# Overlapping two transfers with other phases in the GNN kernel: the last x2 store of the counting phase, and the W2 load for the second GAT layer

A Trainium2 kernel in raw Bass, reviewed for correctness before it was run.

## The reference

~~~python
import numpy as np
import jax
import jax.numpy as jnp
def _softmax(x, axis=-1):
    return jax.nn.softmax(x, axis=axis)
def _gelu(x):
    return jax.nn.gelu(x, approximate=True)
def _silu(x):
    return jax.nn.silu(x)
def _sigmoid(x):
    return jax.nn.sigmoid(x)
def _layernorm(x, axis=-1, eps=1e-05):
    m = jnp.mean(x, axis=axis, keepdims=True)
    v = jnp.var(x, axis=axis, keepdims=True)
    return (x - m) / jnp.sqrt(v + eps)
def _scatter_add(tgt, idx, src, axis=0):
    return tgt.at[idx].add(src)
def _segment_sum(src, seg, n):
    return jax.ops.segment_sum(src, seg, n)
kernel_name = 'mk_gnn_preln_d2_gnn_r8_d5b516'
def setup_inputs(seed: int=0):
    np.random.seed(seed)
    _w = jnp.asarray
    def _rec_inputs():
        import jax
        import jax.numpy as jnp
        _gk = jax.random.key(seed)
        x = -0.0001126 + 1 * jax.random.normal(jax.random.fold_in(_gk, 1), (1250, 768), jnp.float32)
        _s = jax.random.randint(jax.random.fold_in(_gk, 2), (10000,), 0, 1250, jnp.int32)
        _d = jax.random.randint(jax.random.fold_in(_gk, 3), (10000,), 0, 1250, jnp.int32)
        _loop = jnp.arange(1250, dtype=jnp.int32)
        src = jnp.concatenate([_s, _d, _loop])
        dst = jnp.concatenate([_d, _s, _loop])
        _o = jnp.argsort(dst, stable=True)
        src = src[_o]
        dst = dst[_o]
        edge_type_3 = jax.random.randint(jax.random.fold_in(_gk, 12), (21250,), 0, 3, jnp.int32)
        node_type_3 = jax.random.randint(jax.random.fold_in(_gk, 13), (1250,), 0, 3, jnp.int32)
        return (x, src, dst, edge_type_3, node_type_3)
    x, src, dst, edge_type_3, node_type_3 = _rec_inputs()
    def _L0_gnn_setup():
        import jax, jax.numpy as jnp
        import numpy as np
        N = 1250
        E = 20000
        D = 768
        H1, C1 = (4, 192)
        H2, C2 = (2, 96)
        EPS = 1e-05
        NEG_SLOPE = 0.2
        def layer_norm(x, g, b):
            mu = x.mean(-1, keepdims=True)
            var = ((x - mu) ** 2).mean(-1, keepdims=True)
            return (x - mu) * jax.lax.rsqrt(var + EPS) * g + b
        def gat_conv(x, src, dst, W, a_src, a_dst, bias, H, C, n):
            h = (x @ W).reshape(n, H, C)
            s_src = (h * a_src).sum(-1)
            s_dst = (h * a_dst).sum(-1)
            e = jax.nn.leaky_relu(s_src[src] + s_dst[dst], NEG_SLOPE)
            emax = jax.ops.segment_max(e, dst, num_segments=n)
            ee = jnp.exp(e - emax[dst])
            denom = jax.ops.segment_sum(ee, dst, num_segments=n)
            alpha = ee / denom[dst]
            out = jax.ops.segment_sum(alpha[:, :, None] * h[src], dst, num_segments=n)
            return out.reshape(n, H * C) + bias
        key = jax.random.key(seed)
        ks = jax.random.split(key, 16)
        sd = 1.0 / np.sqrt(D)
        inp = {'x': jax.random.normal(ks[0], (N, D), jnp.float32), 'edge_index': jax.random.randint(ks[1], (2, E), 0, N, jnp.int64), 'norm_g': jnp.ones((D,), jnp.float32), 'norm_b': jnp.zeros((D,), jnp.float32), 'W1': jax.random.normal(ks[2], (D, H1 * C1), jnp.float32) * sd, 'a_src1': jax.random.normal(ks[3], (H1, C1), jnp.float32) * sd, 'a_dst1': jax.random.normal(ks[4], (H1, C1), jnp.float32) * sd, 'b1': jnp.zeros((H1 * C1,), jnp.float32), 'W2': jax.random.normal(ks[5], (H1 * C1, H2 * C2), jnp.float32) * sd, 'a_src2': jax.random.normal(ks[6], (H2, C2), jnp.float32) * sd, 'a_dst2': jax.random.normal(ks[7], (H2, C2), jnp.float32) * sd, 'b2': jnp.zeros((H2 * C2,), jnp.float32), 'Wu': jax.random.normal(ks[8], (D + H2 * C2, D), jnp.float32) / np.sqrt(D + H2 * C2), 'bu': jnp.zeros((D,), jnp.float32)}
        return inp
    _L0_gnn_all = _L0_gnn_setup()
    _L0_gnn_in = {k: v for k, v in _L0_gnn_all.items() if k in ('norm_g', 'norm_b', 'W1', 'a_src1', 'a_dst1', 'b1', 'W2', 'a_src2', 'a_dst2', 'b2', 'Wu', 'bu')}
    del _L0_gnn_all
    def _L1_gnn_setup():
        import jax, jax.numpy as jnp
        import numpy as np
        NUM_NODES = 1250
        NUM_EDGES = 20000
        IN_CH = 768
        TYPE_DIM = 128
        HID = 768
        OUT = 768
        NUM_REL = 3
        NUM_NODE_TYPE = 3
        def _glorot(key, shape):
            fan_in, fan_out = (shape[-2], shape[-1])
            lim = (6.0 / (fan_in + fan_out)) ** 0.5
            return jax.random.uniform(key, shape, jnp.float32, -lim, lim)
        def rgcn_conv(h, src, dst, edge_type, w_rel, w_root, bias):
            num_nodes = h.shape[0]
            xw = jnp.einsum('nd,rde->rne', h, w_rel)
            msg = xw[edge_type, src]
            onehot = jax.nn.one_hot(edge_type, NUM_REL, dtype=h.dtype)
            count = jax.ops.segment_sum(onehot, dst, num_segments=num_nodes)
            inv = jnp.where(count > 0, 1.0 / jnp.maximum(count, 1.0), 0.0)
            msg = msg * inv[dst, edge_type][:, None]
            agg = jax.ops.segment_sum(msg, dst, num_segments=num_nodes)
            return agg + h @ w_root + bias
        key = jax.random.key(seed)
        ks = jax.random.split(key, 16)
        d1 = IN_CH + TYPE_DIM
        inp = {'x': jax.random.normal(ks[0], (NUM_NODES, IN_CH), jnp.float32), 'node_type': jax.random.randint(ks[1], (NUM_NODES,), 0, NUM_NODE_TYPE, jnp.int32), 'edge_index': jax.random.randint(ks[2], (2, NUM_EDGES), 0, NUM_NODES, jnp.int32), 'edge_type': jax.random.randint(ks[3], (NUM_EDGES,), 0, NUM_REL, jnp.int32), 'node_emb': jax.random.normal(ks[4], (NUM_NODE_TYPE, TYPE_DIM), jnp.float32), 'w_rel1': _glorot(ks[5], (NUM_REL, d1, d1)), 'w_root1': _glorot(ks[6], (d1, d1)), 'b1': jnp.zeros((d1,), jnp.float32), 'w_rel2': _glorot(ks[7], (NUM_REL, d1, HID)), 'w_root2': _glorot(ks[8], (d1, HID)), 'b2': jnp.zeros((HID,), jnp.float32), 'w_rel3': _glorot(ks[9], (NUM_REL, HID, OUT)), 'w_root3': _glorot(ks[10], (HID, OUT)), 'b3': jnp.zeros((OUT,), jnp.float32)}
        return inp
    _L1_gnn_all = _L1_gnn_setup()
    _L1_gnn_in = {k: v for k, v in _L1_gnn_all.items() if k in ('node_emb', 'w_rel1', 'w_root1', 'b1', 'w_rel2', 'w_root2', 'b2', 'w_rel3', 'w_root3', 'b3')}
    del _L1_gnn_all
    return {'x': x, 'src': src, 'dst': dst, 'edge_type_3': edge_type_3, 'node_type_3': node_type_3, 'L0_gnn_norm_g': _L0_gnn_in['norm_g'], 'L0_gnn_norm_b': _L0_gnn_in['norm_b'], 'L0_gnn_W1': _L0_gnn_in['W1'], 'L0_gnn_a_src1': _L0_gnn_in['a_src1'], 'L0_gnn_a_dst1': _L0_gnn_in['a_dst1'], 'L0_gnn_b1': _L0_gnn_in['b1'], 'L0_gnn_W2': _L0_gnn_in['W2'], 'L0_gnn_a_src2': _L0_gnn_in['a_src2'], 'L0_gnn_a_dst2': _L0_gnn_in['a_dst2'], 'L0_gnn_b2': _L0_gnn_in['b2'], 'L0_gnn_Wu': _L0_gnn_in['Wu'], 'L0_gnn_bu': _L0_gnn_in['bu'], 'L1_gnn_node_emb': _L1_gnn_in['node_emb'], 'L1_gnn_w_rel1': _L1_gnn_in['w_rel1'], 'L1_gnn_w_root1': _L1_gnn_in['w_root1'], 'L1_gnn_b1': _L1_gnn_in['b1'], 'L1_gnn_w_rel2': _L1_gnn_in['w_rel2'], 'L1_gnn_w_root2': _L1_gnn_in['w_root2'], 'L1_gnn_b2': _L1_gnn_in['b2'], 'L1_gnn_w_rel3': _L1_gnn_in['w_rel3'], 'L1_gnn_w_root3': _L1_gnn_in['w_root3'], 'L1_gnn_b3': _L1_gnn_in['b3']}
def reference(x, src, dst, edge_type_3, node_type_3, L0_gnn_norm_g, L0_gnn_norm_b, L0_gnn_W1, L0_gnn_a_src1, L0_gnn_a_dst1, L0_gnn_b1, L0_gnn_W2, L0_gnn_a_src2, L0_gnn_a_dst2, L0_gnn_b2, L0_gnn_Wu, L0_gnn_bu, L1_gnn_node_emb, L1_gnn_w_rel1, L1_gnn_w_root1, L1_gnn_b1, L1_gnn_w_rel2, L1_gnn_w_root2, L1_gnn_b2, L1_gnn_w_rel3, L1_gnn_w_root3, L1_gnn_b3):
    import jax
    import jax.numpy as jnp
    def _L0_gnn_ref(x, edge_index, norm_g, norm_b, W1, a_src1, a_dst1, b1, W2, a_src2, a_dst2, b2, Wu, bu):
        import jax, jax.numpy as jnp
        import numpy as np
        N = 1250
        E = 20000
        D = 768
        H1, C1 = (4, 192)
        H2, C2 = (2, 96)
        EPS = 1e-05
        NEG_SLOPE = 0.2
        def layer_norm(x, g, b):
            mu = x.mean(-1, keepdims=True)
            var = ((x - mu) ** 2).mean(-1, keepdims=True)
            return (x - mu) * jax.lax.rsqrt(var + EPS) * g + b
        def gat_conv(x, src, dst, W, a_src, a_dst, bias, H, C, n):
            h = (x @ W).reshape(n, H, C)
            s_src = (h * a_src).sum(-1)
            s_dst = (h * a_dst).sum(-1)
            e = jax.nn.leaky_relu(s_src[src] + s_dst[dst], NEG_SLOPE)
            emax = jax.ops.segment_max(e, dst, num_segments=n)
            ee = jnp.exp(e - emax[dst])
            denom = jax.ops.segment_sum(ee, dst, num_segments=n)
            alpha = ee / denom[dst]
            out = jax.ops.segment_sum(alpha[:, :, None] * h[src], dst, num_segments=n)
            return out.reshape(n, H * C) + bias
        loops = jnp.arange(N, dtype=edge_index.dtype)
        src = jnp.concatenate([edge_index[0], loops])
        dst = jnp.concatenate([edge_index[1], loops])
        x_norm = layer_norm(x, norm_g, norm_b)
        out1 = gat_conv(x_norm, src, dst, W1, a_src1, a_dst1, b1, H1, C1, N)
        out2 = gat_conv(out1, src, dst, W2, a_src2, a_dst2, b2, H2, C2, N)
        combined = jnp.concatenate([x, out2], axis=-1)
        return combined @ Wu + bu
    def _L1_gnn_ref(x, node_type, edge_index, edge_type, node_emb, w_rel1, w_root1, b1, w_rel2, w_root2, b2, w_rel3, w_root3, b3):
        import jax, jax.numpy as jnp
        import numpy as np
        NUM_NODES = 1250
        NUM_EDGES = 20000
        IN_CH = 768
        TYPE_DIM = 128
        HID = 768
        OUT = 768
        NUM_REL = 3
        NUM_NODE_TYPE = 3
        def _glorot(key, shape):
            fan_in, fan_out = (shape[-2], shape[-1])
            lim = (6.0 / (fan_in + fan_out)) ** 0.5
            return jax.random.uniform(key, shape, jnp.float32, -lim, lim)
        def rgcn_conv(h, src, dst, edge_type, w_rel, w_root, bias):
            num_nodes = h.shape[0]
            xw = jnp.einsum('nd,rde->rne', h, w_rel)
            msg = xw[edge_type, src]
            onehot = jax.nn.one_hot(edge_type, NUM_REL, dtype=h.dtype)
            count = jax.ops.segment_sum(onehot, dst, num_segments=num_nodes)
            inv = jnp.where(count > 0, 1.0 / jnp.maximum(count, 1.0), 0.0)
            msg = msg * inv[dst, edge_type][:, None]
            agg = jax.ops.segment_sum(msg, dst, num_segments=num_nodes)
            return agg + h @ w_root + bias
        src, dst = (edge_index[0], edge_index[1])
        h = jnp.concatenate([x, node_emb[node_type]], axis=-1)
        h = jax.nn.relu(rgcn_conv(h, src, dst, edge_type, w_rel1, w_root1, b1))
        h = jax.nn.relu(rgcn_conv(h, src, dst, edge_type, w_rel2, w_root2, b2))
        h = jax.nn.relu(rgcn_conv(h, src, dst, edge_type, w_rel3, w_root3, b3))
        return h
    edge_index = jnp.stack([src, dst])
    h = jnp.maximum(_layernorm(x, axis=-1), 0.0)
    x = x + _L0_gnn_ref(h, edge_index, L0_gnn_norm_g, L0_gnn_norm_b, L0_gnn_W1, L0_gnn_a_src1, L0_gnn_a_dst1, L0_gnn_b1, L0_gnn_W2, L0_gnn_a_src2, L0_gnn_a_dst2, L0_gnn_b2, L0_gnn_Wu, L0_gnn_bu)
    h = jnp.maximum(_layernorm(x, axis=-1), 0.0)
    x = x + _L1_gnn_ref(h, node_type_3, edge_index, edge_type_3, L1_gnn_node_emb, L1_gnn_w_rel1, L1_gnn_w_root1, L1_gnn_b1, L1_gnn_w_rel2, L1_gnn_w_root2, L1_gnn_b2, L1_gnn_w_rel3, L1_gnn_w_root3, L1_gnn_b3)
    return x
_drawn_inputs = setup_inputs
def setup_inputs(seed=0):
    import zlib
    import numpy as np
    out = dict(_drawn_inputs(seed))
    spreads = {'L0_gnn_norm_g': (1.0, 0.6),
     'L0_gnn_norm_b': (0.0, 0.1),
     'L0_gnn_b1': (0.0, 0.1),
     'L0_gnn_b2': (0.0, 0.1),
     'L0_gnn_bu': (0.0, 0.1),
     'L1_gnn_b1': (0.0, 0.1),
     'L1_gnn_b2': (0.0, 0.1),
     'L1_gnn_b3': (0.0, 0.1)}
    factors = {'L0_gnn_a_src1': 4.204, 'L0_gnn_a_dst1': 8.0, 'L0_gnn_a_src2': 8.0, 'L0_gnn_a_dst2': 8.0}
    for name, (base, spread) in spreads.items():
        noise = np.random.default_rng([zlib.crc32(name.encode()), seed]).standard_normal(out[name].shape)
        drawn = base * np.exp(spread * noise) if base else spread * noise
        out[name] = jnp.asarray(drawn.astype(out[name].dtype))
    for name, factor in factors.items():
        out[name] = (out[name] * factor).astype(out[name].dtype)
    return out
~~~

## The kernel before

This version passed the check below.

Parts that the change does not touch are left out, as marked.

~~~python
from contextlib import ExitStack
import concourse.bass as bass
from concourse import mybir
ALU = mybir.AluOpType
ACT = mybir.ActivationFunctionType
AX = mybir.AxisListType
F32 = mybir.dt.float32
F32R = mybir.dt.float32r
BF16 = mybir.dt.bfloat16
I16 = mybir.dt.int16
I32 = mybir.dt.int32
P = 128
EPS = 1e-5
SLOPE = 0.2
NEG = -1e30
TYPE_STEP = 4096
GROUP = 32
def ds(start, size):
    return bass.ds(start, size)
def gnn_kernel(nc, A, out):
    N, D = A["x"].shape
    E = A["src"].shape[0]
    R, D1 = A["w_all1"].shape[0] - 1, A["w_all1"].shape[1]
    TD = A["L1_gnn_node_emb"].shape[1]
    H1, C1 = A["L0_gnn_a_src1"].shape
    H2, C2 = A["L0_gnn_a_src2"].shape
    T = -(-N // P)
    NP = T * P
    LAST = N - (T - 1) * P
    DK = D // P
    ET = -(-E // P)
    EA, EB = P * P, ET - P
    EFULL = E // P - P
    NG = NP // GROUP
    GC = R * GROUP
    QG = P // GROUP
    SB = 512 // GC
    assert SB * 2 >= T and D % P == 0 and T % 2 == 0 and EFULL >= 0
    root = ExitStack()
    def sb(ctx, name, shape, dt):
        return ctx.enter_context(nc.sbuf_tensor(name, shape, dt))
    def pb(ctx, name, shape, dt=F32):
        return ctx.enter_context(nc.psum_tensor(name, shape, dt))
    def sem(ctx, name):
        return ctx.enter_context(nc.semaphore(name))
    counts_dram = nc.dram_tensor("counts_scratch", [R, T, P, T * P], F32, kind="Internal").ap()
    x2_dram = nc.dram_tensor("x2_scratch", [NP, D], F32, kind="Internal").ap()
    uvrow_dram = [nc.dram_tensor(f"uvrow_scratch{i}", [2 * H * T, P], F32, kind="Internal").ap()
                  for i, H in enumerate((H1, H2))]
    with root:
        ident = sb(root, "ident", [P, P], F32)
# ... lines 52 to 54 left out
        x2_st = sb(root, "x2_bn", [P, T, 2, 6], F32)
        s_xin, s_wu2, s_kept = (sem(root, n) for n in ("x2_part_in", "wu2_in", "x2_stored"))
        h1e = acc[:].rearrange("p t d -> p (t d)")[:, 0:T * H1 * (C1 + 1)].rearrange(
            "p (t h c) -> p t h c", t=T, h=H1)
        gat = ExitStack()
        with gat:
            C0 = sb(gat, "C0", [P, T, NP], F32)
            sc1 = sb(gat, "scores1", [P, 2, H1, T], F32)
            with ExitStack() as first:
                x = sb(first, "x", [P, T, D], F32)
                w1 = sb(first, "w1", [P, DK, D], F32)
                wu = sb(first, "wu", [P, DK, D], F32)
                gb = sb(first, "norm_gb", [P, 2, DK], F32)
                eps = sb(first, "eps", [P, 1], F32)
                x_mv = sb(first, "x_mean_var", [P, 5, T], F32)
                s_xpad, s_x, s_w, s_gb = (sem(first, n) for n in ("x_padded", "x_in", "w_in", "gb_in"))
                with ExitStack() as ctx:
                    count_edges(nc, A, ctx, sb, pb, sem, ident, inv_g, C0, acc, counts_dram, x2_dram, locals())
                with ExitStack() as ctx:
                    norm_and_project(nc, A, ctx, sb, pb, sem, ident, inv_g, inv, h1e, sc1, locals())
            neg = sb(gat, "neg", [P, T, NP], BF16)
            out1 = sb(gat, "out1", [P, T, D], F32)
            with ExitStack() as ctx:
                gat_attention(nc, A, ctx, sb, pb, sem, ident, C0, neg, h1e, out1, H1, C1, "1",
                              uvrow_dram[0], sc1, True, locals())
            h2e = sb(gat, "h2e", [P, T, H2, C2 + 1], F32)
            sc2 = sb(gat, "scores2", [P, 2, H2, T], F32)
            wu_a = sb(gat, "wu_a", [P, D], F32)
            wu_b = sb(gat, "wu_b", [H2 * C2 - P + 1, D], F32)
            with ExitStack() as ctx:
                project2(nc, A, ctx, sb, pb, sem, ident, out1, h2e, sc2, locals())
            out2 = out1[:, :, 0:H2 * C2]
            with ExitStack() as ctx:
                gat_attention(nc, A, ctx, sb, pb, sem, ident, C0, neg, h2e, out2, H2, C2, "2",
                              uvrow_dram[1], sc2, False, locals())
            with ExitStack() as ctx:
                update_x(nc, A, ctx, sb, pb, sem, ident, out2, x2_dram, locals())
        with ExitStack() as ctx:
            rgcn(nc, A, ctx, sb, pb, sem, ident, inv, x2_dram, counts_dram, out, locals())
def count_edges(nc, A, ctx, sb, pb, sem, ident, inv_g, C0, acc, counts_dram, x2_dram, dims):
    T, NP, ET, EA, EB, EFULL = (dims[k] for k in ("T", "NP", "ET", "EA", "EB", "EFULL"))
    NG, GC, QG, SB, R, E = (dims[k] for k in ("NG", "GC", "QG", "SB", "R", "E"))
    STEP = 6
    VISITS = -(-ET // STEP)
    COUNT_BITS = VISITS.bit_length()
    RANGE_BITS = ET.bit_length() + COUNT_BITS
    INVERSE = (1 << 16) // STEP + 1
    assert all(x * INVERSE >> 16 == x // STEP for x in range(ET + STEP))
    PAIR = 2 * QG
# ... lines 104 to 107 left out
    D, DK = dims["D"], dims["DK"]
    HALF = D // 2
# ... lines 110 to 131 left out
    stage = [sb(ctx, f"count_stage{i}", [P, R, T, P], F32R) for i in range(2)]
    zero_b = sb(ctx, "zero_b", [P, 512], BF16)
    cnt_ps = [[pb(ctx, f"cnt_ps{i}{b}", [P, 512]) for b in range(2)] for i in range(2)]
    misc = pb(ctx, "misc_ps", [P, 512])
    deg = pb(ctx, "deg_ps", [P, 512])
    y = pb(ctx, "y_ps", [P, 2, 512])
    s_pad, s_load, s_edge_f, s_const = (sem(ctx, n) for n in ("pad_set", "edges_in", "edges_conv", "consts"))
    s_tr, s_cols, s_dve, s_bc, s_pre, s_row, s_table = (sem(ctx, n) for n in (
        "edges_turned", "cols_ready", "dve_step", "span_bc", "visits_summed", "row_ready", "table_ready"))
    s_free, s_hot, s_group, s_copied = (sem(ctx, n) for n in ("slot_free", "hot_ready", "group_done", "group_copied"))
    s_inv, s_c0 = (sem(ctx, n) for n in ("inv_done", "c0_tile_done"))
    s_out = [sem(ctx, f"counts_stored{i}") for i in range(2)]
    s_spanb = sem(ctx, "span_copied")
    s_st, s_agg, s_sd, s_inv_sd, s_aff = (sem(ctx, n) for n in (
        "x_statistics", "x_aggregated", "x_sd", "x_1_over_sd", "x_affine"))
    s_h, s_turn, s_hT, s_y, s_yc, s_x2, s_kept = (sem(ctx, n) for n in (
        "h_ready", "h_turned", "hT_ready", "y_done", "y_copied", "x2_summed", "x2_part_stored"))
    def ranges(eng):
        def read(g):
            word = eng.value_load(table[0:1, ds(g, 1)], min_val=0, max_val=(NG * VISITS << RANGE_BITS) - 1)
            return (word % (1 << RANGE_BITS) // (1 << COUNT_BITS), word % (1 << COUNT_BITS),
                    word // (1 << RANGE_BITS))
        return read
    with nc.Block() as block:
        @block.sync
        def _(sp):
            sp.wait_ge(s_pad, 1)
            for i, name in enumerate(("src", "dst", "edge_type_3")):
                a = A[name]
                sp.dma_start(raw[:, i, 0, :], a[0:EA].rearrange("(j p) -> j p", p=P)).then_inc(s_load, 16)
                if EFULL:
                    sp.dma_start(raw[0:EFULL, i, 1, :],
                                 a[EA:EA + EFULL * P].rearrange("(j p) -> j p", p=P)).then_inc(s_load, 16)
                if EB > EFULL:
                    rest = E - EA - EFULL * P
                    sp.dma_start(raw[EFULL:EB, i, 1, 0:rest],
                                 a[EA + EFULL * P:E].rearrange("(j p) -> j p", j=1)).then_inc(s_load, 16)
            w1, gb, LAST = (dims[k] for k in ("w1", "gb", "LAST"))
            sp.wait_ge(s_xpad, 1)
            sp.dma_start(x[:, 0:T - 1, :], A["x"][0:(T - 1) * P].rearrange("(t p) d -> p t d", p=P)).then_inc(s_x, 16)
            sp.dma_start(x[0:LAST, T - 1, :], A["x"][(T - 1) * P:]).then_inc(s_x, 16)
            sp.dma_start(wu[:], A["L0_gnn_Wu"][0:D].rearrange("(k p) n -> p k n", p=P)).then_inc(s_w, 16)
            with nc.allow_non_contiguous_dma(reason="two vectors of one column per feature tile"):
                sp.dma_start(gb[:, 0, :], A["L0_gnn_norm_g"].rearrange("(k p) -> p k", p=P)).then_inc(s_gb, 16)
                sp.dma_start(gb[:, 1, :], A["L0_gnn_norm_b"].rearrange("(k p) -> p k", p=P)).then_inc(s_gb, 16)
            sp.dma_start(w1[:], A["L0_gnn_W1"].rearrange("(k p) n -> p k n", p=P)).then_inc(s_gb, 16)
            for half in range(2):
                sp.sem_inc(s_out[half], 16 * R)
            with sp.Fori(0, T // 2) as t2:
                for half in range(2):
                    sp.wait_ge(s_copied, PAIR * t2 + QG * (half + 1) + 2)
                    for r in range(R):
                        sp.dma_start(counts_dram[r, ds(2 * t2 + half, 1)].rearrange("o p n -> (o p) n"),
                                     stage[half][:, r].rearrange("p t d -> p (t d)").bitcast(F32)).then_inc(s_out[half], 16)
                    sp.wait_ge(s_x2, 2 * t2 + half + 1)
                    sp.dma_start(x2_dram[ds((2 * t2 + half) * P, P), :], x2).then_inc(s_kept, 16)
            for half in range(2):
                sp.wait_ge(s_out[half], 16 * R * (T // 2 + 1))
            sp.wait_ge(s_kept, 16 * (T + 1))
        @block.gpsimd
        def _(pool):
            pool.memset(dims["x"][:, T - 1, :], 0.0).then_inc(dims["s_xpad"], 1)
            pool.memset(ones[:], 1.0).then_inc(s_const, 1)
            pool.memset(eps[:], EPS).then_inc(s_const, 1)
            pool.memset(zero_b[:], 0.0).then_inc(s_const, 1)
            pool.iota(iota_src[:], [[1, NP]], base=0, channel_multiplier=0,
                      allow_small_or_imprecise_dtypes=True).then_inc(s_const, 1)
            pool.iota(iota_key[:].rearrange("p (g r i) -> p g r i", g=NG, r=R),
                      [[GROUP, NG], [TYPE_STEP, R], [1, GROUP]], base=0, channel_multiplier=0,
                      allow_small_or_imprecise_dtypes=True).then_inc(s_const, 1)
            pool.iota(jcol[:], [[1, ET]], base=0, channel_multiplier=0,
                      allow_small_or_imprecise_dtypes=True).then_inc(s_const, 1)
            pool.iota(gcol[:], [[GROUP - 1, 2]], base=0, channel_multiplier=GROUP,
                      allow_small_or_imprecise_dtypes=True).then_inc(s_const, 1)
# ... lines 206 to 211 left out
            with pool.Fori(0, T // 2) as t2:
                for half in range(2):
# ... lines 214 to 222 left out
                    pool.tensor_tensor(diag, diag, ident[:], ALU.add).then_inc(s_c0, 1)
                    pool.wait_ge(s_yc, t + 2)
                    pool.tensor_tensor(x2, x2, x[:, ds(t, 1), :].rearrange("p o d -> p (o d)"),
                                       ALU.add).then_inc(s_x2, 1)
        N_CONST = 9
        @block.vector
        def _(dve):
# ... lines 230 to 248 left out
            last.then_inc(s_spanb, 1)
            dve.wait_ge(s_tr, 1)
            nc.vector.tensor_copy(src_col[:], misc[:, 0:2 * P])
            nc.vector.tensor_copy(ones_b[:], ones[:, 0:1])
# ... lines 253 to 302 left out
            nc.vector.tensor_tensor(table[:], shifted[:], spans_i[:, 0:NG], ALU.bitwise_or).then_inc(s_table, 1)
            dve.wait_ge(s_x, 32)
            for t in range(T):
                for c in range(2):
# ... lines 307 to 337 left out
        def _(act):
# ... lines 339 to 344 left out
            with act.Fori(0, T // 2) as t2:
                for q in range(PAIR):
                    half, part = q // QG, q % QG
                    t = 2 * t2 + half
                    if part == 0:
                        nc.scalar.activation(h, x[:, ds(t, 1), :].rearrange("p o d -> p (o d)"), ACT.Relu,
                                             bias=x_mv[:, 4, ds(t, 1)], scale=x_mv[:, 3, ds(t, 1)]).then_inc(s_h, 1)
                    act.wait_ge(s_group, PAIR * t2 + q + 1)
                    if part == 0:
# ... lines 354 to 362 left out
                    if part == 0:
                        act.wait_ge(s_turn, t + 1)
                        nc.scalar.copy(hT[:, 0:4 * P], misc[:])
                        nc.scalar.copy(hT[:, 4 * P:6 * P].rearrange("p (k n) -> p k n", k=2),
                                       y[:, :, HALF:HALF + P]).then_inc(s_hT, 1)
                    if part == QG - 1:
                        act.wait_ge(s_y, t + 1)
                        act.wait_ge(s_kept, 16 * (t + 1))
                        nc.scalar.copy(x2.rearrange("p (c n) -> p c n", c=2), y[:, :, 0:HALF]).then_inc(s_yc, 1)
        @block.tensor
        def _(pe):
            pe.wait_ge(s_edge_f, 1)
            pe.wait_ge(s_const, N_CONST)
            for half in range(2):
                nc.tensor.transpose(misc[:, half * P:(half + 1) * P], edges[:, 0, half], ident[:])
                last = nc.tensor.transpose(misc[:, (2 + half) * P:(3 + half) * P], key[:, half], ident[:])
            last.then_inc(s_tr, 1)
            pe.wait_ge(s_spanb, 1)
            for m in range(2):
# ... lines 382 to 397 left out
            with pe.Fori(0, T) as t:
                for q in range(QG):
# ... lines 400 to 418 left out
                    if q == 0:
                        pe.wait_ge(s_h, t + 1)
                        pe.wait_ge(s_yc, t + 1)
                        for k in range(DK):
                            to = misc[:, k * P:(k + 1) * P] if k < 4 else y[:, k - 4, HALF:HALF + P]
                            last = nc.tensor.transpose(to, h[:, k * P:(k + 1) * P], ident[:])
                        last.then_inc(s_turn, 1)
                    else:
                        pe.wait_ge(s_hT, t + 1)
                        pe.wait_ge(s_w, 16)
                        for k in (2 * q - 2, 2 * q - 1):
                            for c in range(2):
# ... lines 431 to 433 left out
                        if q == QG - 1:
                            last.then_inc(s_y, 1)
def norm_and_project(nc, A, ctx, sb, pb, sem, ident, inv_g, inv, h1e, sc1, dims):
    T, D, DK, H1, C1, R, QG = (dims[k] for k in ("T", "D", "DK", "H1", "C1", "R", "QG"))
    HALF = D // 2
    HH = H1 // 2
# ... lines 440 to 443 left out
    xhat = [sb(ctx, f"xhat{i}", [P, D], F32) for i in range(2)]
    xT = [sb(ctx, f"xT{i}", [P, DK, P], F32) for i in range(2)]
    st = sb(ctx, "bn", [P, 2, 2, 6], F32)
    mv = sb(ctx, "mean_var", [P, 2, 4], F32)
# ... lines 448 to 450 left out
    s_ab, s_prod, s_seen, s_score = (sem(ctx, n) for n in ("a1_in", "h1_a_done", "steps_seen", "scores_done"))
    s_d, s_var, s_sd, s_h, s_xhat = (sem(ctx, n) for n in ("dve_step", "var_ready", "sd_ready", "h_again", "xhat_ready"))
    s_turn, s_xT, s_h1p, s_h1 = (sem(ctx, n) for n in ("xhat_turned", "xT_ready", "h1_done", "h1_copied"))
    s_ones = sem(ctx, "h1_ones")
    with nc.Block() as block:
        @block.sync
        def _(sp):
            for i, name in enumerate(("src", "dst")):
                sp.dma_start(a_bc[:, i].rearrange("p h c -> p (h c)"),
                             A[f"L0_gnn_a_{name}1"].rearrange("(a h) c -> a (h c)", a=1)
                             .to_broadcast([P, H1 * C1])).then_inc(s_ab, 16)
            for q in range(QG):
                for r in range(R):
                    sp.dma_start(inv[q * GROUP:(q + 1) * GROUP, r, :],
                                 inv_g[r * GROUP:(r + 1) * GROUP, q, :]).then_inc(s_inv, 16)
            sp.wait_ge(s_inv, 16 * QG * R)
        @block.gpsimd
        def _(pool):
            pool.memset(h1e[:, :, :, C1:C1 + 1], 1.0).then_inc(s_ones, 1)
        @block.vector
        def _(dve):
            def front(t, i):
                dve.wait_ge(s_h, t + 1)
                for c in range(2):
                    last = nc.vector.bn_stats(st[:, i, c, :], h[i][:, c * HALF:(c + 1) * HALF])
                last.then_inc(s_d, 1)
                dve.wait_ge(s_d, 2 * t + 1)
                dve.sem_inc(s_seen, 1)
                nc.vector.bn_aggr(mv[:, i, 0:2], st[:, i].rearrange("p c s -> p (c s)")).then_inc(s_var, 1)
                dve.wait_ge(s_sd, t + 1)
                nc.vector.reciprocal(mv[:, i, 3:4], mv[:, i, 2:3]).then_inc(s_d, 1)
                dve.wait_ge(s_d, 2 * t + 2)
                if not isinstance(t, int):
                    dve.wait_ge(s_turn, t - 1)
                nc.vector.tensor_scalar(xhat[i][:], h[i][:], mv[:, i, 0:1], mv[:, i, 3:4],
                                        ALU.subtract, ALU.mult).then_inc(s_xhat, 1)
# ... lines 487 to 507 left out
        def _(act):
            act.wait_ge(s_gb, 48)
            def front(t, i):
                nc.scalar.activation(h[i][:], x[:, ds(t, 1), :].rearrange("p o d -> p (o d)"), ACT.Relu,
                                     bias=x_mv[:, 4, ds(t, 1)], scale=x_mv[:, 3, ds(t, 1)]).then_inc(s_h, 1)
                act.wait_ge(s_var, t + 1)
                nc.scalar.activation(mv[:, i, 2:3], mv[:, i, 1:2], ACT.Sqrt, bias=eps[:]).then_inc(s_sd, 1)
            def affine(t, i):
                act.wait_ge(s_turn, t + 1)
                for k in range(DK):
                    last = nc.scalar.activation(xT[i][:, k, :], turn[i][:, k * P:(k + 1) * P], ACT.Identity,
                                                bias=gb[:, 1, k:k + 1], scale=gb[:, 0, k:k + 1])
                last.then_inc(s_xT, 1)
            def take(t, i):
                act.wait_ge(s_h1p, t + 1)
                dst = h1e[:, ds(t, 1), :, 0:C1].rearrange("p o h c -> p (o h) c")
                for c in range(2):
                    last = nc.scalar.copy(dst[:, c * HH:(c + 1) * HH, :],
                                          hp[i][:, c, 0:HALF].rearrange("p (h c) -> p h c", h=HH))
                last.then_inc(s_h1, 1)
            front(0, 0)
            front(1, 1)
            affine(0, 0)
            with act.Fori(0, T // 2 - 1) as t2:
                for i in range(2):
                    front(2 * t2 + i + 2, i)
                    affine(2 * t2 + i + 1, 1 - i)
                    take(2 * t2 + i, i)
            affine(T - 1, 1)
            take(T - 2, 0)
            take(T - 1, 1)
        @block.tensor
        def _(pe):
            pe.wait_ge(s_gb, 48)
            pe.sem_inc(s_h1, 2)
            def turned(t, i):
                pe.wait_ge(s_xhat, t + 1)
                for k in range(DK):
                    last = nc.tensor.transpose(turn[i][:, k * P:(k + 1) * P], xhat[i][:, k * P:(k + 1) * P], ident[:])
                last.then_inc(s_turn, 1)
            def product(t, i):
                pe.wait_ge(s_xT, t + 1)
                pe.wait_ge(s_h1, t + 1)
                for k in range(DK):
                    for c in range(2):
                        last = nc.tensor.matmul(hp[i][:, c, 0:HALF], xT[i][:, k, :], w1[:, k, c * HALF:(c + 1) * HALF],
                                                start=(k == 0), stop=(k == DK - 1))
                last.then_inc(s_h1p, 1)
            turned(0, 0)
# ... lines 557 to 563 left out
def gat_attention(nc, A, ctx, sb, pb, sem, ident, C0, neg, he, o, H, C, n, uvrow_dram, sc, make_neg, dims):
    T, NP = dims["T"], dims["NP"]
    HT = H * T
    W = 5
# ... lines 568 to 576 left out
    rden = sb(ctx, f"rden{n}", [P, T], F32)
    junk = dims["out1"][:].rearrange("p t d -> p (t d)")[:, 0:2 * NP].rearrange("p (i n) -> p i n", i=2)
    acc = pb(ctx, f"acc{n}", [P, T, 256])
    tp = pb(ctx, f"turn{n}", [P, 1536])
    s_junk, s_tr, s_row, s_rst, s_abc = (sem(ctx, f"{x}{n}") for x in (
        "reduced", "rows_turned", "rows_copied", "rows_stored", "s_src_spread"))
    s_ct, s_neg, s_d, s_uv = (sem(ctx, f"{x}{n}") for x in ("c0_turned", "neg_done", "dve_step", "uv_done"))
    s_b, s_beyond = sem(ctx, f"b_in{n}"), sem(ctx, f"beyond_set{n}")
    s_uvin = [sem(ctx, f"uv_in{n}{i}") for i in range(2)]
    s_lin, s_z, s_e, s_w, s_used, s_o = (sem(ctx, f"{x}{n}") for x in (
        "linear_done", "z_done", "exp_done", "weight_done", "weight_used", "head_out"))
    assert H < W and 2 * HT <= P and T % W == 0
    with nc.Block() as block:
        @block.sync
        def _(sp):
            sp.dma_start(b_bc[:].rearrange("p h c -> p (h c)"),
                         A[f"L0_gnn_b{n}"].rearrange("(a d) -> a d", a=1).to_broadcast([P, H * C])).then_inc(s_b, 16)
            rows = uvrow_dram.rearrange("(h r) p -> h (r p)", h=H)
            for h in range(H):
                sp.wait_ge(s_row, 1 + h)
                sp.dma_start(uvrow_dram[2 * T * h:2 * T * (h + 1)], uvrow[:, h]).then_inc(s_rst, 16)
                sp.wait_ge(s_rst, 16 * (h + 1))
                if h >= 2:
                    sp.wait_ge(s_z, T * (h - 1))
                sp.dma_start(uv_bc[h % 2][:].rearrange("p w n -> p (w n)"),
                             rows[h:h + 1].to_broadcast([P, 2 * NP])).then_inc(s_uvin[h % 2], 16)
        turns = [("s_src", h) for h in range(min(2, H))] + ([("neg", t) for t in range(T)] if make_neg else []) + \
                [("s_src", h) for h in range(2, H)]
        def turned(i):
            return tp[:, 0:NP] if i % 2 else acc[:].rearrange("p t c -> p (t c)")[:, 1024:1024 + NP]
        @block.gpsimd
        def _(pool):
            if make_neg:
                pool.memset(beyond[:], -NEG).then_inc(s_beyond, 1)
        @block.vector
        def _(dve):
# ... lines 613 to 657 left out
            for i in range(HT):
# ... lines 659 to 661 left out
                nc.vector.scalar_tensor_tensor(big[:, i % W], big[:, i % W], 1.0, C0[:, i % T], ALU.min,
                                               ALU.mult).then_inc(s_w, 1)
                if i % T == 1 and i > T:
                    take(i // T - 1)
            take(H - 1)
        @block.scalar
        def _(act):
# ... lines 669 to 676 left out
            for h in range(H):
                act.wait_ge(s_tr, 1 + h)
                nc.scalar.copy(uvrow[:, h], tp[0:2 * T, 512 * (h % 2):512 * (h % 2) + P]).then_inc(s_row, 1)
            act.wait_ge(s_uv, H)
# ... lines 681 to 696 left out
        def _(pe):
# ... lines 698 to 709 left out
            pe.wait_ge(s_abc, H)
            if make_neg:
                pe.wait_ge(s_neg, T)
            for h in range(H):
                pe.wait_ge(s_uv, h + 1)
                if h >= 2:
                    pe.wait_ge(s_row, h - 1)
                nc.tensor.transpose(tp[0:2 * T, 512 * (h % 2):512 * (h % 2) + P],
                                    uv[:, h].rearrange("p w t -> p (w t)"), ident[:]).then_inc(s_tr, 1)
            for h in range(H):
                for k in range(T):
                    pe.wait_ge(s_w, h * T + k + 1)
                    for t in range(T):
                        if h and k == 0 and t % 2 == 0:
                            pe.wait_ge(s_o, T * (h - 1) + t + 2)
                        last = nc.tensor.matmul(acc[:, t, 0:C + 1], big[:, k % W, t * P:(t + 1) * P], he[:, k, h, :],
                                                start=(k == 0 and t % 2 == 0), stop=(k == T - 1),
                                                skip_group_check=True)
                    last.then_inc(s_used, 1)
def project2(nc, A, ctx, sb, pb, sem, ident, out1, h2e, sc2, dims):
    T, D, DK, H2, C2 = (dims[k] for k in ("T", "D", "DK", "H2", "C2"))
    w2 = sb(ctx, "w2", [P, DK, H2 * C2], F32)
    a_bc = sb(ctx, "a_bc2", [P, 2, H2, C2], F32)
    prod = sb(ctx, "h2_a", [P, 2, H2, C2], F32)
    s_ab, s_prod, s_score = (sem(ctx, x) for x in ("a2_in", "h2_a_done", "scores2_done"))
    oT = [sb(ctx, f"oT{i}", [P, DK, P], F32) for i in range(2)]
    tp = [pb(ctx, f"o_turn{i}", [P, 1024]) for i in range(2)]
    hp = [pb(ctx, f"h2_ps{i}", [P, 512]) for i in range(2)]
    s_w, s_one, s_tr, s_oT, s_mm, s_h2 = (sem(ctx, x) for x in (
        "w2_in", "ones_set", "o_turned", "oT_copied", "h2_done", "h2_copied"))
    with nc.Block() as block:
        @block.sync
        def _(sp):
            sp.dma_start(w2[:], A["L0_gnn_W2"].rearrange("(k p) n -> p k n", p=P)).then_inc(s_w, 16)
            for i, name in enumerate(("src", "dst")):
                sp.dma_start(a_bc[:, i].rearrange("p h c -> p (h c)"),
                             A[f"L0_gnn_a_{name}2"].rearrange("(a h) c -> a (h c)", a=1)
                             .to_broadcast([P, H2 * C2])).then_inc(s_ab, 16)
            acc, wa, wb, x2_dram = (dims[k] for k in ("acc", "wu_a", "wu_b", "x2_dram"))
            sp.dma_start(acc[:, :, 0:D], x2_dram.rearrange("(t p) d -> p t d", p=P)).then_inc(dims["s_xin"], 16)
            sp.dma_start(wa[:], A["L0_gnn_Wu"][D:D + P]).then_inc(dims["s_wu2"], 16)
            K1 = H2 * C2 - P
            sp.dma_start(wb[0:K1], A["L0_gnn_Wu"][D + P:D + H2 * C2]).then_inc(dims["s_wu2"], 16)
            sp.dma_start(wb[K1:K1 + 1], A["L0_gnn_bu"].rearrange("(a d) -> a d", a=1)).then_inc(dims["s_wu2"], 16)
        @block.gpsimd
        def _(pool):
            pool.memset(h2e[:, :, :, C2:C2 + 1], 1.0).then_inc(s_one, 1)
        @block.tensor
        def _(pe):
            pe.wait_ge(s_w, 16)
            def turn(t):
                if t >= 2:
                    pe.wait_ge(s_oT, t - 1)
                for k in range(DK):
                    last = nc.tensor.transpose(tp[t % 2][:, k * P:(k + 1) * P], out1[:, t, k * P:(k + 1) * P], ident[:])
                last.then_inc(s_tr, 1)
            turn(0)
            for t in range(T):
                if t + 1 < T:
                    turn(t + 1)
                pe.wait_ge(s_oT, t + 1)
                if t >= 2:
                    pe.wait_ge(s_h2, t - 1)
                for k in range(DK):
                    last = nc.tensor.matmul(hp[t % 2][:, 0:H2 * C2], oT[t % 2][:, k, :], w2[:, k, :],
                                            start=(k == 0), stop=(k == DK - 1))
                last.then_inc(s_mm, 1)
        @block.scalar
        def _(act):
            for t in range(T):
                act.wait_ge(s_tr, t + 1)
                if t >= 2:
                    act.wait_ge(s_mm, t - 1)
                nc.scalar.copy(oT[t % 2][:].rearrange("p k n -> p (k n)"), tp[t % 2][:, 0:D]).then_inc(s_oT, 1)
        @block.vector
        def _(dve):
            for t in range(T):
                dve.wait_ge(s_mm, t + 1)
                nc.vector.tensor_copy(h2e[:, t, :, 0:C2],
                                      hp[t % 2][:, 0:H2 * C2].rearrange("p (h c) -> p h c", h=H2)).then_inc(s_h2, 1)
                if t == 0:
                    dve.wait_ge(s_ab, 32)
                dve.wait_ge(s_h2, t + 1)
                if t:
                    dve.wait_ge(s_score, t)
# ... lines 795 to 799 left out
def update_x(nc, A, ctx, sb, pb, sem, ident, out2, x2_dram, dims):
    T, D, HC = dims["T"], dims["D"], dims["H2"] * dims["C2"]
    HALF = D // 2
# ... lines 803 to 811 left out
    with nc.Block() as block:
        @block.gpsimd
        def _(pool):
            pool.memset(ob[0][K1:K1 + 1], 1.0)
            pool.memset(ob[1][K1:K1 + 1], 1.0).then_inc(s_one, 1)
        @block.sync
        def _(sp):
            for t in range(T):
                sp.wait_ge(s_x2, t + 1)
                sp.dma_start(x2_dram[t * P:(t + 1) * P], acc[:, t, 0:D]).then_inc(s_kept, 16)
        @block.tensor
        def _(pe):
            pe.wait_ge(s_w, 48)
            pe.wait_ge(s_one, 1)
            def turn(t):
                if t >= 2:
                    pe.wait_ge(s_oT, t - 1)
                nc.tensor.transpose(tp[t % 2][:, 0:P], out2[:, t, 0:P], ident[:])
                nc.tensor.transpose(tp[t % 2][0:K1, P:2 * P], out2[:, t, P:HC], ident[:]).then_inc(s_tr, 1)
            turn(0)
            for t in range(T):
                if t + 1 < T:
                    turn(t + 1)
                pe.wait_ge(s_oT, t + 1)
                if t >= 2:
                    pe.wait_ge(s_x2, t - 1)
                for c in range(2):
                    dst = y[t % 2][:, 512 * c:512 * c + HALF]
                    nc.tensor.matmul(dst, oa[t % 2][:], wa[:, c * HALF:(c + 1) * HALF], start=True, stop=False)
                    last = nc.tensor.matmul(dst, ob[t % 2][:], wb[:, c * HALF:(c + 1) * HALF], start=False, stop=True)
                last.then_inc(s_mm, 1)
        @block.scalar
        def _(act):
            for t in range(T):
                act.wait_ge(s_tr, t + 1)
                if t >= 2:
                    act.wait_ge(s_mm, t - 1)
                nc.scalar.copy(oa[t % 2][:], tp[t % 2][:, 0:P])
                nc.scalar.copy(ob[t % 2][0:K1], tp[t % 2][0:K1, P:2 * P]).then_inc(s_oT, 1)
        @block.vector
        def _(dve):
            for t in range(T):
                dve.wait_ge(s_mm, t + 1)
                if t == 0:
                    dve.wait_ge(s_xin, 16)
                p = acc[:, t, 0:D].rearrange("p (c n) -> p c n", c=2)
                nc.vector.tensor_tensor(p, p, y[t % 2][:].rearrange("p (c n) -> p c n", c=2)[:, :, 0:HALF],
                                        ALU.add).then_inc(s_x2, 1)
                dve.wait_ge(s_x2, t + 1)
                for c in range(2):
                    nc.vector.bn_stats(st[:, t, c, :], acc[:, t, c * HALF:(c + 1) * HALF])
def rgcn(nc, A, ctx, sb, pb, sem, ident, inv, x2_dram, counts_dram, out, dims):
    T, NP, N, D, DK, LAST, R = (dims[k] for k in ("T", "NP", "N", "D", "DK", "LAST", "R"))
    TD, D1 = dims["TD"], dims["D1"]
    KT = [D1 // P, D1 // P, DK]
    NO = [D1, D, D]
    NC = [n // 2 for n in NO]
    L = len(KT)
    KM, NM = max(KT), max(NC)
    TASKS, AGGS = 2 * (R + 1), 2 * R
    LAG = 2
    CS, BANKS = 5, 4
# ... lines 874 to 914 left out
    with nc.Block() as block:
# ... lines 916 to 973 left out
        def _(pe):
            pe.sem_inc(s_aps, CS)
            pe.wait_ge(s_emb, 48)
            def turn(l, t):
                kt = KT[l]
                if l == 0:
                    pe.wait_ge(s_h, t + 1)
                    pe.wait_ge(s_hot, 1)
                else:
# ... lines 983 to 985 left out
                if t >= 2:
                    pe.wait_ge(s_hT, T * l + t - 1)
                for k in range(DK if l == 0 else kt):
                    last = nc.tensor.transpose(aps[:, t % 2, k * P:(k + 1) * P], acc[:, t, k * P:(k + 1) * P], ident[:])
                if l == 0:
                    last = nc.tensor.matmul(aps[:, t % 2, D:D + TD], emb[:], acc[0:R, t, D:D + P],
                                            start=True, stop=True, skip_group_check=True)
                last.then_inc(s_turn, 1)
            def transform_tile(l, q, parity, m, w):
                bank = tps[:, (T * parity + m) % BANKS, 0:NC[l]]
                pe.wait_ge(s_tfree, T * (TASKS * l + q) + m + 1)
                pe.wait_ge(s_hT, T * l + m + 1)
                for k in range(KT[l]):
                    if m == 0:
# ... lines 1000 to 1035 left out
        def _(act):
# ... lines 1037 to 1039 left out
            act.wait_ge(s_aff, 1)
            act.wait_ge(s_kept, 16 * T)
            def split_piece(l, pair, parity, k, w=wh):
                i = slot(l, parity, k)
# ... lines 1044 to 1049 left out
            def turned(l, t):
                kt = KT[l]
                act.wait_ge(s_turn, T * l + t + 1)
                nc.scalar.activation(hTh[:, 0:kt, t * P:(t + 1) * P],
                                     aps[:, t % 2, 0:kt * P].rearrange("p (k n) -> p k n", k=kt),
# ... lines 1055 to 1062 left out
            for t in range(T + 1):
                if t < T:
                    nc.scalar.activation(acc[:, t, 0:D], acc[:, t, 0:D], ACT.Relu, bias=mv[:, 4, t:t + 1],
                                         scale=mv[:, 3, t:t + 1]).then_inc(s_h, 1)
                if t < KT[0]:
                    split_piece(0, 0, 0, t)
# ... lines 1069 to 1086 left out
        def _(dve):
# ... lines 1088 to 1105 left out
            def turned(l, t):
# ... lines 1107 to 1111 left out
                if l == 0:
                    nc.vector.tensor_tensor(lo, ps, hi, ALU.subtract).then_inc(s_hT, 1)
                else:
                    nc.vector.scalar_tensor_tensor(lo, ps, 0.0, hi, ALU.max, ALU.subtract).then_inc(s_hT, 1)
            def start_acc(l):
                dve.wait_ge(s_bias, 16 * (l + 1))
                dve.wait_ge(s_turn, T * (l + 1))
                for t in range(T):
                    last = nc.vector.tensor_copy(acc[:, t, 0:NO[l]], bias[:, 0:NO[l]])
# ... lines 1121 to 1173 left out
_OUT = ((1250, 768), "float32")
def kernel(**inputs):
# ... lines 1176 to 1183 left out
    for name, value in inputs.items():
        a = np.ascontiguousarray(value)
        arrays[f"in_{name}"] = a
        aps[name] = nc.dram_tensor(f"in_{name}", a.shape, mybir.dt.from_np(a.dtype), kind="ExternalInput").ap()
    out = nc.dram_tensor("out", _OUT[0], F32, kind="ExternalOutput").ap()
# ... lines 1189 to 1192 left out
~~~

## The change

The change takes two DMA latencies off the critical path. The sync engine no longer waits at the end of `count_edges` for the last partial-x2 store. The semaphore moves to the enclosing scope, and the two engines that overwrite the buffer in `norm_and_project` wait for it just before they do so. W2 gets a tile in the `gat` scope and is loaded at the start of the first attention, so `project2` finds it already in SBUF.

~~~diff
--- before.py
+++ after.py
@@ -66,15 +66,18 @@
                 wu = sb(first, "wu", [P, DK, D], F32)
                 gb = sb(first, "norm_gb", [P, 2, DK], F32)
                 eps = sb(first, "eps", [P, 1], F32)
                 x_mv = sb(first, "x_mean_var", [P, 5, T], F32)
-                s_xpad, s_x, s_w, s_gb = (sem(first, n) for n in ("x_padded", "x_in", "w_in", "gb_in"))
+                s_xpad, s_x, s_w, s_gb, s_part_kept = (sem(first, n) for n in (
+                    "x_padded", "x_in", "w_in", "gb_in", "x2_part_stored"))
                 with ExitStack() as ctx:
                     count_edges(nc, A, ctx, sb, pb, sem, ident, inv_g, C0, acc, counts_dram, x2_dram, locals())
                 with ExitStack() as ctx:
                     norm_and_project(nc, A, ctx, sb, pb, sem, ident, inv_g, inv, h1e, sc1, locals())
             neg = sb(gat, "neg", [P, T, NP], BF16)
             out1 = sb(gat, "out1", [P, T, D], F32)
+            w2 = sb(gat, "w2", [P, DK, H2 * C2], F32)
+            s_w2 = sem(gat, "w2_in")
             with ExitStack() as ctx:
                 gat_attention(nc, A, ctx, sb, pb, sem, ident, C0, neg, h1e, out1, H1, C1, "1",
                               uvrow_dram[0], sc1, True, locals())
             h2e = sb(gat, "h2e", [P, T, H2, C2 + 1], F32)
@@ -143,10 +146,11 @@
     s_out = [sem(ctx, f"counts_stored{i}") for i in range(2)]
     s_spanb = sem(ctx, "span_copied")
     s_st, s_agg, s_sd, s_inv_sd, s_aff = (sem(ctx, n) for n in (
         "x_statistics", "x_aggregated", "x_sd", "x_1_over_sd", "x_affine"))
-    s_h, s_turn, s_hT, s_y, s_yc, s_x2, s_kept = (sem(ctx, n) for n in (
-        "h_ready", "h_turned", "hT_ready", "y_done", "y_copied", "x2_summed", "x2_part_stored"))
+    s_h, s_turn, s_hT, s_y, s_yc, s_x2 = (sem(ctx, n) for n in (
+        "h_ready", "h_turned", "hT_ready", "y_done", "y_copied", "x2_summed"))
+    s_kept = dims["s_part_kept"]
     def ranges(eng):
         def read(g):
             word = eng.value_load(table[0:1, ds(g, 1)], min_val=0, max_val=(NG * VISITS << RANGE_BITS) - 1)
             return (word % (1 << RANGE_BITS) // (1 << COUNT_BITS), word % (1 << COUNT_BITS),
@@ -186,9 +190,8 @@
                     sp.wait_ge(s_x2, 2 * t2 + half + 1)
                     sp.dma_start(x2_dram[ds((2 * t2 + half) * P, P), :], x2).then_inc(s_kept, 16)
             for half in range(2):
                 sp.wait_ge(s_out[half], 16 * R * (T // 2 + 1))
-            sp.wait_ge(s_kept, 16 * (T + 1))
         @block.gpsimd
         def _(pool):
             pool.memset(dims["x"][:, T - 1, :], 0.0).then_inc(dims["s_xpad"], 1)
             pool.memset(ones[:], 1.0).then_inc(s_const, 1)
@@ -465,8 +468,9 @@
                                  inv_g[r * GROUP:(r + 1) * GROUP, q, :]).then_inc(s_inv, 16)
             sp.wait_ge(s_inv, 16 * QG * R)
         @block.gpsimd
         def _(pool):
+            pool.wait_ge(dims["s_part_kept"], 16 * (T + 1))
             pool.memset(h1e[:, :, :, C1:C1 + 1], 1.0).then_inc(s_ones, 1)
         @block.vector
         def _(dve):
             def front(t, i):
@@ -527,8 +531,9 @@
                 last.then_inc(s_h1, 1)
             front(0, 0)
             front(1, 1)
             affine(0, 0)
+            act.wait_ge(dims["s_part_kept"], 16 * (T + 1))
             with act.Fori(0, T // 2 - 1) as t2:
                 for i in range(2):
                     front(2 * t2 + i + 2, i)
                     affine(2 * t2 + i + 1, 1 - i)
@@ -590,8 +595,11 @@
         @block.sync
         def _(sp):
             sp.dma_start(b_bc[:].rearrange("p h c -> p (h c)"),
                          A[f"L0_gnn_b{n}"].rearrange("(a d) -> a d", a=1).to_broadcast([P, H * C])).then_inc(s_b, 16)
+            if make_neg:
+                sp.dma_start(dims["w2"][:],
+                             A["L0_gnn_W2"].rearrange("(k p) n -> p k n", p=P)).then_inc(dims["s_w2"], 16)
             rows = uvrow_dram.rearrange("(h r) p -> h (r p)", h=H)
             for h in range(H):
                 sp.wait_ge(s_row, 1 + h)
                 sp.dma_start(uvrow_dram[2 * T * h:2 * T * (h + 1)], uvrow[:, h]).then_inc(s_rst, 16)
@@ -727,21 +735,20 @@
                                                 skip_group_check=True)
                     last.then_inc(s_used, 1)
 def project2(nc, A, ctx, sb, pb, sem, ident, out1, h2e, sc2, dims):
     T, D, DK, H2, C2 = (dims[k] for k in ("T", "D", "DK", "H2", "C2"))
-    w2 = sb(ctx, "w2", [P, DK, H2 * C2], F32)
+    w2, s_w = dims["w2"], dims["s_w2"]
     a_bc = sb(ctx, "a_bc2", [P, 2, H2, C2], F32)
     prod = sb(ctx, "h2_a", [P, 2, H2, C2], F32)
     s_ab, s_prod, s_score = (sem(ctx, x) for x in ("a2_in", "h2_a_done", "scores2_done"))
     oT = [sb(ctx, f"oT{i}", [P, DK, P], F32) for i in range(2)]
     tp = [pb(ctx, f"o_turn{i}", [P, 1024]) for i in range(2)]
     hp = [pb(ctx, f"h2_ps{i}", [P, 512]) for i in range(2)]
-    s_w, s_one, s_tr, s_oT, s_mm, s_h2 = (sem(ctx, x) for x in (
-        "w2_in", "ones_set", "o_turned", "oT_copied", "h2_done", "h2_copied"))
+    s_one, s_tr, s_oT, s_mm, s_h2 = (sem(ctx, x) for x in (
+        "ones_set", "o_turned", "oT_copied", "h2_done", "h2_copied"))
     with nc.Block() as block:
         @block.sync
         def _(sp):
-            sp.dma_start(w2[:], A["L0_gnn_W2"].rearrange("(k p) n -> p k n", p=P)).then_inc(s_w, 16)
             for i, name in enumerate(("src", "dst")):
                 sp.dma_start(a_bc[:, i].rearrange("p h c -> p (h c)"),
                              A[f"L0_gnn_a_{name}2"].rearrange("(a h) c -> a (h c)", a=1)
                              .to_broadcast([P, H2 * C2])).then_inc(s_ab, 16)
~~~

## The check

The check is the build for the chip, then a run in the instruction-level simulator with its race detector on. The run must end, and the outputs must be finite and agree with the reference within bounds. The ways it can end:

A. it passes
B. a data race: two accesses to the same memory (SBUF, PSUM or DRAM) that nothing orders, a PSUM bank conflict among them
C. a semaphore race: a wait that different increments can meet, or an increment or clear that is not ordered with a wait and can change what the wait sees
D. deadlock or hang: instructions wait on each other for ever, whether the build finds the cycle, the simulator stops, or the run times out
E. NaN or inf turns up in an output or on the way
F. wrong values: finite, but they differ from the reference by more than the check allows
G. a read of memory that was never written or still holds another tile's data, or an access out of bounds
H. the build refuses the kernel: no space, an operand or instruction that the hardware rules do not allow, or a check of the builder such as low-precision accumulation
I. the chip stops the program with an error

## The review, before the run

**x2 staging buffer, the place that matters for ordering.** The last `sp.dma_start(x2_dram[...], x2)` can now still be reading `x2` when `count_edges` ends. The definition of `x2` is not shown. It is used as an access pattern, `acc` is passed to `count_edges`, and the new waits guard only writers of `h1e`, which is a view of `acc`. All three point to `x2` lying in `acc`, which belongs to the root scope, so later allocations cannot reuse its bytes.

Two engines are visible writing `acc` in `norm_and_project`. Pool's `memset(h1e[..., C1:C1 + 1])` now follows `pool.wait_ge(dims["s_part_kept"], 16 * (T + 1))`. ACT's `take` runs only inside or after the `Fori`, and the new ACT wait stands before that loop. The earlier `front(0,0)`, `front(1,1)` and `affine(0,0)` write `h`, `mv` and `xT`. DVE reads h1 only after `take`.

**Counts.** With T = 10 the target is 176. In `count_edges`, ACT at t = 0 already needs 16, so one seed of 16 exists, and the ten stores add 160. The removed SP wait used the same target and passed. Store t is issued after `s_x2`, which follows `s_yc`, which follows ACT's wait for `16 * (t + 1)`. Only one store is therefore in flight at a time, and 176 is reached only when every store has landed. No different set of increments can meet the wait, and nothing waits in a cycle.

**Semaphore lifetime.** `s_part_kept` lives in `first`, which covers both phases. Its last increment is observed by ACT and Pool before that scope closes. `s_w2` lives in `gat`, and PE observes it in `project2`.

**x2_dram.** `project2` reads it on SP, which no longer waits for the stores itself. ACT and Pool have observed completion, and the block boundaries that the kernel already relies on for reusing memory carry that order to SP. `s_out` is still waited on, so `stage` and `counts_dram` are unaffected. DMAs that outlive a block already occur in this kernel with `s_xin` and `s_wu2`.

**W2.** There is one load, under `if make_neg`, so only the first attention issues it. It adds 16, and `pe.wait_ge(s_w, 16)` matches. The tile's bytes belonged to the `first` scope, whose `wu` and `w1` loads were consumed before that scope closed. `dims["w2"]` and `dims["s_w2"]` exist in `locals()` at both calls. Shape, dtype and access pattern are unchanged.

**SBUF space, the place that deserves the least trust.** W2 takes 6·192·4 = 4608 bytes per partition, now held through both attentions. The second attention is the peak:

- The root scope takes about 37.1 KB: `acc` 35840, plus `ident`, `x2_st`, `inv` and `inv_g`.
- `gat` takes C0 51200, neg 25600, out1 30720, sc1 320, h2e 7760, sc2 160, wu_a and wu_b 6144, and w2 4608. The running sum is about 163.6 KB.
- The attention itself takes two `uv_bc` of 10240, `big` 25600 if fp32, `b_bc` 768, `uvrow` 1024, and uv and rden 200. The sum is about 211.7 KB.

The Trainium skill's SBUF page gives about 208 KiB usable, which is 212,992 bytes. About 1.3 KB remains for the tiles in the omitted lines. `junk` is laid over `out1`. `assert H < W` suggests that the spread scores use slots of `big`. `beyond` is probably a one-column bias. Small [P, H, T] tiles are 80 bytes each, so it should fit, narrowly. The first attention is about 10 KB smaller, and `project2` is far below the limit.

**Numerics and PSUM.** No arithmetic, bank or matmul flag changes, and no read of unwritten data appears.

Chances: A 0.83, B 0.05, C 0.02, D 0.01, E 0.005, F 0.01, G 0.01, H 0.06, I 0.005.

Forecast: A

## The result

The version passed the check.

## Which parts matter

Each of these was run through the same check:

- the change without its part at lines 77 to 148 (from `with ExitStack() as ctx:`) of the kernel before: was refused by the build ("AssertionError: semaphore name "x2_part_stored" already allocated /   line 73, in gnn_kernel: count_edges(nc, A, ctx, sb, pb, sem, ident, inv_g, C0, acc, counts_dram, x2_dram, locals()) /   line 148, in count_edges: s_h, s_turn, s_hT, s_y, s_yc, s_x2, s_kept = (sem(ctx, n) for n in (")
- the change without its part at lines 738 to 743 (from `s_w, s_one, s_tr, s_oT, s_mm, s_h2 = (sem(ctx, x) for x in (`) of the kernel before: was refused by the build ("AssertionError: semaphore name "w2_in" already allocated /   line 88, in gnn_kernel: project2(nc, A, ctx, sb, pb, sem, ident, out1, h2e, sc2, locals()) /   line 746, in project2: s_w, s_one, s_tr, s_oT, s_mm, s_h2 = (sem(ctx, x) for x in (")

## Why

As far as the printed lines show, the change holds because the one wait it removes is replaced by waits in front of the engines that next overwrite the same bytes. The moved buffer and semaphores also outlive their last use.

**The last x2 store.** The line `sp.wait_ge(s_kept, 16 * (T + 1))` is gone, so the final `sp.dma_start(x2_dram[ds((2 * t2 + half) * P, P), :], x2)` may still read `x2` when `count_edges` ends. The definition of `x2` is in a left-out line. The new waits stand before writers of `h1e`, a view of `acc`, so `x2` very probably lies in `acc`, in the root scope. Tiles that `norm_and_project` allocates, such as `xhat` and `xT`, then cannot land on it.

The visible writers of `h1e` are both held:

- Pool runs `pool.wait_ge(dims["s_part_kept"], 16 * (T + 1))` before its memset of the ones columns.
- ACT runs `act.wait_ge(dims["s_part_kept"], 16 * (T + 1))` before the `Fori` that contains the first `take`. What it issues earlier (`front(0, 0)`, `front(1, 1)`, `affine(0, 0)`) writes `mv` and `xT`, which are tiles of their own, and `h`, whose definition is in a left-out line.

Without Pool's wait, its memset of the ones columns could meet the store's read. That is not run.

**The count.** N = 1250 gives T = 10, so the target is 176. ACT already needs 16 at t = 0, before any store can be issued, so there is a seed of 16, and ten stores add 160. ACT's copy for tile t waits for `16 * (t + 1)`. Pool's add waits for that copy through `s_yc`, and SP's store waits for the add through `s_x2`. So at most one store is in flight, and 176 means that all have landed. A lower target, such as `16 * T`, could be met with the last store still in flight; that is not run.

**Semaphore scope and names.** `s_part_kept` now belongs to `first`, which covers the counting and the projection. `s_w2` belongs to `gat`. The old inner semaphores of the same names had to go. With the list in `count_edges` left as it was (and the later `w2` and `s_w2` allocations in `gat` missing too), the build stopped at `semaphore name "x2_part_stored" already allocated`. With the list in `project2` left, and its W2 load with it, it stopped at `semaphore name "w2_in" already allocated`. These two runs show that names must be unique among live scopes. They say nothing of the ordering.

**W2.** The load is issued once, under `if make_neg`, and adds 16. In `project2`, `pe.wait_ge(s_w, 16)` now waits on that same semaphore through `w2, s_w = dims["w2"], dims["s_w2"]`. The tile is allocated after `first` closes, so it can take bytes that `first` used. Block boundaries must order the earlier users before the load, as they already had to for other reused memory.

**Space.** W2 is 4608 bytes per partition and is now live during the second attention, where it was not before. The build accepted it. The review's sum leaves little room, but left-out tiles keep the true margin unknown.

**Not settled.** No run leaves out the Pool wait, the ACT wait, the removal of SP's wait or the W2 move alone. Whether each new wait is needed, or only sufficient, therefore rests on the code. How the block boundary carries the stores' completion to SP's later read of `x2_dram` is not shown in code; the race detector accepted it.

## On a chip

The pass does not show that the hidden latencies save time on a chip. The ordering should carry over: by the Trainium skill's page "DMA: Bandwidth & Descriptors", only the full increment of 16 means that a transfer's data has landed, and the code waits for 176 with at most one x2 store in flight, and for the full 16 of the single W2 load.

## The review in hindsight

The forecast was right. The deciding step was the chain in "Store t is issued after `s_x2`, which follows `s_yc`, which follows ACT's wait for `16 * (t + 1)`", together with the finding that the writers of `h1e` are the ones now held. That settled the count and, as far as the printed lines show, the race.

One check was missing. The review went through semaphore lifetimes but never the names. The left-out-part runs show that a nested scope may not allocate a name that an outer scope still holds, so removing "x2_part_stored" and "w2_in" from the inner lists was essential to the build. The diff shows both removals, so the point could have been closed in a line.

The space sum was useful and rightly marked as the least certain place. It stayed an estimate because some tiles are in left-out lines.

## What to carry to other kernels

When a wait is moved from the end of one phase into the next, list every engine that writes the buffer in the new phase (and, if the wait was for a write into the buffer, such as a load, every engine that reads it), and find the wait in front of its first such access. If the wait was for a store, also find what orders the store before each later access to its destination. Check that the target counts the seed plus every transfer, and that buffer and semaphore live in a scope that covers the last wait. When a semaphore moves to an outer scope, remove its old allocation inside: the build refuses a second live semaphore of the same name. A tile that moves outward adds its bytes to the peak of every phase that it newly spans, so add that peak up again.
